# Context transposes for batches 1 to 3 moved from TensorE and PSUM to block loads and VectorE 32x32 transposes

A Trainium2 kernel in raw Bass, reviewed for correctness before it was run.

## The reference

~~~python
import numpy as np
import jax
import jax.numpy as jnp
def _softmax(x, axis=-1):
    return jax.nn.softmax(x, axis=axis)
def _gelu(x):
    return jax.nn.gelu(x, approximate=True)
def _silu(x):
    return jax.nn.silu(x)
def _sigmoid(x):
    return jax.nn.sigmoid(x)
def _layernorm(x, axis=-1, eps=1e-05):
    m = jnp.mean(x, axis=axis, keepdims=True)
    v = jnp.var(x, axis=axis, keepdims=True)
    return (x - m) / jnp.sqrt(v + eps)
def _scatter_add(tgt, idx, src, axis=0):
    return tgt.at[idx].add(src)
def _segment_sum(src, seg, n):
    return jax.ops.segment_sum(src, seg, n)
kernel_name = 'mk_flamingo_gated_d1_seqx_r4_cb415b'
def setup_inputs(seed: int=0):
    np.random.seed(seed)
    _w = jnp.asarray
    def _rec_inputs():
        import jax
        import jax.numpy as jnp
        _rk = jax.random.key(seed)
        x = -0.0003929 + 0.9999 * jax.random.normal(jax.random.fold_in(_rk, 1), (4, 512, 256), jnp.float32)
        _lenS = 512 - jax.random.randint(jax.random.fold_in(_rk, 7), (4,), 0, max(1, 512 // 4) + 1, jnp.int32)
        _lenS2 = 512 - jax.random.randint(jax.random.fold_in(_rk, 8), (4,), 0, max(1, 512 // 4) + 1, jnp.int32)
        _ctx_1024P = jax.random.normal(jax.random.fold_in(_rk, 11), (4, 16, 256), jnp.float32)
        _ctx_1024c = jax.random.dirichlet(jax.random.fold_in(_rk, 511), 0.3 * jnp.ones((16,), jnp.float32), (4, 512))
        _ctx_1024t = jnp.einsum('bsk,bkd->bsd', _ctx_1024c, _ctx_1024P)
        _ctx_1024t = _ctx_1024t * jax.lax.rsqrt(jnp.mean(jnp.square(_ctx_1024t)) + 1e-12) * 0.953939
        ctx_1024 = 2.81802e-05 + 1.00001 * (_ctx_1024t + 0.3 * jax.random.normal(jax.random.fold_in(_rk, 611), (4, 512, 256), jnp.float32))
        _validS = jnp.arange(512)[None, :] < _lenS[:, None]
        _validS2 = jnp.arange(512)[None, :] < _lenS2[:, None]
        _causal = jnp.tril(jnp.ones((512, 512), dtype=bool))
        mask_BxS2_bf1 = jnp.ones((4, 512), dtype=bool)
        _g = jax.random.normal(jax.random.fold_in(_rk, 9001), (2, 1), jnp.float32)
        _g = jnp.sign(_g) * jnp.maximum(jnp.abs(_g), 1.0) + (_g == 0) * 1.0
        g_xattn = _g[0]
        g_ffn = _g[1]
        return (x, ctx_1024, mask_BxS2_bf1, g_xattn, g_ffn)
    x, ctx_1024, mask_BxS2_bf1, g_xattn, g_ffn = _rec_inputs()
    def _L0_xattn_setup():
        import jax, jax.numpy as jnp
        import numpy as np
        B, N, D_MODEL, H, W = (4, 1024, 256, 16, 64)
        D_K = D_MODEL // H
        def _look_around(x, pad_value):
            pad_width = [(0, 0), (1, 0), (0, 0)] + [(0, 0)] * (x.ndim - 3)
            padded = jnp.pad(x, pad_width, constant_values=pad_value)
            return jnp.concatenate([padded[:, :-1], padded[:, 1:]], axis=2)
        def _local_attention(q, k, v, mask):
            b, h, n, d = q.shape
            nw = n // W
            scale = d ** (-0.5)
            bq = (q * scale).reshape(b * h, nw, W, d)
            bk = _look_around(k.reshape(b * h, nw, W, d), 0.0)
            bv = _look_around(v.reshape(b * h, nw, W, d), 0.0)
            pos = jnp.arange(n).reshape(1, nw, W)
            bq_t = pos
            bq_k = _look_around(pos, -1)
            causal = bq_t[..., :, None] >= bq_k[..., None, :]
            valid = (bq_k != -1)[..., None, :]
            kmask = _look_around(mask.reshape(b, nw, W), False)
            kmask = jnp.repeat(kmask, h, axis=0)[:, :, None, :]
            full_mask = causal & valid & kmask
            sim = jnp.einsum('bnid,bnjd->bnij', bq, bk)
            sim = jnp.where(full_mask, sim, jnp.finfo(sim.dtype).min)
            attn = jax.nn.softmax(sim, axis=-1)
            out = jnp.einsum('bnij,bnjd->bnid', attn, bv)
            return out.reshape(b, h, n, d)
        key = jax.random.key(seed)
        ks = jax.random.split(key, 12)
        mk = lambda k, shape: jax.random.normal(k, shape, dtype=jnp.float32)
        inp = {'query': mk(ks[0], (B, N, D_MODEL)), 'key': mk(ks[1], (B, N, D_MODEL)), 'value': mk(ks[2], (B, N, D_MODEL)), 'mask': jnp.ones((B, N), dtype=bool)}
        scale = 0.02
        for i, nm in enumerate(['q', 'k', 'v', 'o']):
            inp[f'W_{nm}'] = mk(ks[3 + 2 * i], (D_MODEL, D_MODEL)) * scale
            inp[f'b_{nm}'] = jnp.zeros((D_MODEL,), dtype=jnp.float32)
        return inp
    _L0_xattn_all = _L0_xattn_setup()
    _L0_xattn_in = {k: v for k, v in _L0_xattn_all.items() if k in ('W_q', 'b_q', 'W_k', 'b_k', 'W_v', 'b_v', 'W_o', 'b_o')}
    del _L0_xattn_all
    def _L0_ffn_setup():
        import jax, jax.numpy as jnp
        import numpy as np
        import math
        D_MODEL = 256
        N_EXPERTS = 16
        D_FF = 1024
        CAP_FACTOR = 1.25
        MIN_CAPACITY = 4
        def _capacity(num_tokens, num_experts):
            cap = math.floor(CAP_FACTOR * num_tokens / num_experts)
            cap += cap % 2
            return max(cap, MIN_CAPACITY)
        def _top1_router(gate_logits, capacity):
            s, e = gate_logits.shape
            probs = jax.nn.softmax(gate_logits, axis=-1)
            top1 = jnp.argmax(gate_logits, axis=-1)
            mask = jax.nn.one_hot(top1, e, dtype=jnp.int32)
            ranks = jnp.cumsum(mask, axis=0) - 1
            mask = mask * (ranks < capacity).astype(jnp.int32)
            rank1 = jnp.sum(mask * ranks, axis=-1)
            ranks_oh = jax.nn.one_hot(rank1, capacity, dtype=probs.dtype)
            weight = mask.astype(probs.dtype) * probs
            combine_weights = weight[:, :, None] * ranks_oh[:, None, :]
            sec_mask = combine_weights > 0
            return (combine_weights, sec_mask)
        key = jax.random.key(seed)
        k1, k2, k3, k4 = jax.random.split(key, 4)
        x = jax.random.normal(k1, (4, 512, D_MODEL), dtype=jnp.float32)
        gate_w = jax.random.normal(k2, (N_EXPERTS, D_MODEL), dtype=jnp.float32) * math.sqrt(0.1 / D_MODEL)
        w1 = jax.random.normal(k3, (N_EXPERTS, D_MODEL, D_FF), dtype=jnp.float32) * (1.0 / math.sqrt(D_MODEL))
        w2 = jax.random.normal(k4, (N_EXPERTS, D_FF, D_MODEL), dtype=jnp.float32) * (1.0 / math.sqrt(D_FF))
        return {'x': x, 'gate_w': gate_w, 'w1': w1, 'w2': w2}
    _L0_ffn_all = _L0_ffn_setup()
    _L0_ffn_in = {k: v for k, v in _L0_ffn_all.items() if k in ('gate_w', 'w1', 'w2')}
    del _L0_ffn_all
    return {'x': x, 'ctx_1024': ctx_1024, 'mask_BxS2_bf1': mask_BxS2_bf1, 'g_xattn': g_xattn, 'g_ffn': g_ffn, 'L0_xattn_W_q': _L0_xattn_in['W_q'], 'L0_xattn_b_q': _L0_xattn_in['b_q'], 'L0_xattn_W_k': _L0_xattn_in['W_k'], 'L0_xattn_b_k': _L0_xattn_in['b_k'], 'L0_xattn_W_v': _L0_xattn_in['W_v'], 'L0_xattn_b_v': _L0_xattn_in['b_v'], 'L0_xattn_W_o': _L0_xattn_in['W_o'], 'L0_xattn_b_o': _L0_xattn_in['b_o'], 'L0_ffn_gate_w': _L0_ffn_in['gate_w'], 'L0_ffn_w1': _L0_ffn_in['w1'], 'L0_ffn_w2': _L0_ffn_in['w2']}
def reference(x, ctx_1024, mask_BxS2_bf1, g_xattn, g_ffn, L0_xattn_W_q, L0_xattn_b_q, L0_xattn_W_k, L0_xattn_b_k, L0_xattn_W_v, L0_xattn_b_v, L0_xattn_W_o, L0_xattn_b_o, L0_ffn_gate_w, L0_ffn_w1, L0_ffn_w2):
    import jax
    import jax.numpy as jnp
    def _L0_xattn_ref(query, key, value, mask, W_q, b_q, W_k, b_k, W_v, b_v, W_o, b_o):
        import jax, jax.numpy as jnp
        import numpy as np
        B, N, D_MODEL, H, W = (4, 1024, 256, 16, 64)
        D_K = D_MODEL // H
        def _look_around(x, pad_value):
            pad_width = [(0, 0), (1, 0), (0, 0)] + [(0, 0)] * (x.ndim - 3)
            padded = jnp.pad(x, pad_width, constant_values=pad_value)
            return jnp.concatenate([padded[:, :-1], padded[:, 1:]], axis=2)
        def _local_attention(q, k, v, mask):
            b, h, n, d = q.shape
            nw = n // W
            scale = d ** (-0.5)
            bq = (q * scale).reshape(b * h, nw, W, d)
            bk = _look_around(k.reshape(b * h, nw, W, d), 0.0)
            bv = _look_around(v.reshape(b * h, nw, W, d), 0.0)
            pos = jnp.arange(n).reshape(1, nw, W)
            bq_t = pos
            bq_k = _look_around(pos, -1)
            causal = bq_t[..., :, None] >= bq_k[..., None, :]
            valid = (bq_k != -1)[..., None, :]
            kmask = _look_around(mask.reshape(b, nw, W), False)
            kmask = jnp.repeat(kmask, h, axis=0)[:, :, None, :]
            full_mask = causal & valid & kmask
            sim = jnp.einsum('bnid,bnjd->bnij', bq, bk)
            sim = jnp.where(full_mask, sim, jnp.finfo(sim.dtype).min)
            attn = jax.nn.softmax(sim, axis=-1)
            out = jnp.einsum('bnij,bnjd->bnid', attn, bv)
            return out.reshape(b, h, n, d)
        b, n, _ = query.shape
        def proj(x, Wm, bias):
            return (x @ Wm.T + bias).reshape(b, n, H, D_K).transpose(0, 2, 1, 3)
        q = proj(query, W_q, b_q)
        k = proj(key, W_k, b_k)
        v = proj(value, W_v, b_v)
        x = _local_attention(q, k, v, mask)
        x = x.transpose(0, 2, 1, 3).reshape(b, n, H * D_K)
        return x @ W_o.T + b_o
    def _L0_ffn_ref(x, gate_w, w1, w2):
        import jax, jax.numpy as jnp
        import numpy as np
        import math
        D_MODEL = 256
        N_EXPERTS = 16
        D_FF = 1024
        CAP_FACTOR = 1.25
        MIN_CAPACITY = 4
        def _capacity(num_tokens, num_experts):
            cap = math.floor(CAP_FACTOR * num_tokens / num_experts)
            cap += cap % 2
            return max(cap, MIN_CAPACITY)
        def _top1_router(gate_logits, capacity):
            s, e = gate_logits.shape
            probs = jax.nn.softmax(gate_logits, axis=-1)
            top1 = jnp.argmax(gate_logits, axis=-1)
            mask = jax.nn.one_hot(top1, e, dtype=jnp.int32)
            ranks = jnp.cumsum(mask, axis=0) - 1
            mask = mask * (ranks < capacity).astype(jnp.int32)
            rank1 = jnp.sum(mask * ranks, axis=-1)
            ranks_oh = jax.nn.one_hot(rank1, capacity, dtype=probs.dtype)
            weight = mask.astype(probs.dtype) * probs
            combine_weights = weight[:, :, None] * ranks_oh[:, None, :]
            sec_mask = combine_weights > 0
            return (combine_weights, sec_mask)
        tokens = x.reshape(-1, D_MODEL)
        s = tokens.shape[0]
        capacity = _capacity(s, N_EXPERTS)
        gate_logits = tokens.astype(jnp.float32) @ gate_w.T
        combine_weights, sec_mask = _top1_router(gate_logits, capacity)
        dispatch = jnp.einsum('sec,sd->ecd', sec_mask.astype(tokens.dtype), tokens)
        h = jax.nn.gelu(jnp.einsum('ecd,edf->ecf', dispatch, w1))
        expert_out = jnp.einsum('ecf,efd->ecd', h, w2)
        out = jnp.einsum('sec,ecd->sd', combine_weights.astype(tokens.dtype), expert_out)
        return out.reshape(x.shape)
    x = x + jnp.tanh(g_xattn[0]) * _L0_xattn_ref(_layernorm(x, axis=-1), ctx_1024, ctx_1024, mask_BxS2_bf1, L0_xattn_W_q, L0_xattn_b_q, L0_xattn_W_k, L0_xattn_b_k, L0_xattn_W_v, L0_xattn_b_v, L0_xattn_W_o, L0_xattn_b_o)
    x = x + jnp.tanh(g_ffn[0]) * _L0_ffn_ref(_layernorm(x, axis=-1), L0_ffn_gate_w, L0_ffn_w1, L0_ffn_w2)
    return x
_drawn_inputs = setup_inputs
def setup_inputs(seed=0):
    import zlib
    import numpy as np
    out = dict(_drawn_inputs(seed))
    spreads = {'L0_xattn_b_q': (0.0, 0.8),
     'L0_xattn_b_k': (0.0, 0.8),
     'L0_xattn_b_v': (0.0, 0.294),
     'L0_xattn_b_o': (0.0, 0.1)}
    factors = {'L0_xattn_W_q': 8.0, 'L0_xattn_W_k': 8.0}
    for name, (base, spread) in spreads.items():
        noise = np.random.default_rng([zlib.crc32(name.encode()), seed]).standard_normal(out[name].shape)
        drawn = base * np.exp(spread * noise) if base else spread * noise
        out[name] = jnp.asarray(drawn.astype(out[name].dtype))
    for name, factor in factors.items():
        out[name] = (out[name] * factor).astype(out[name].dtype)
    return out
~~~

## The kernel before

This version passed the check below.

Parts that the change does not touch are left out, as marked.

~~~python
from contextlib import ExitStack
import concourse.bass as bass
from concourse import mybir
F32 = mybir.dt.float32
BF16 = mybir.dt.bfloat16
U32 = mybir.dt.uint32
ALU = mybir.AluOpType
ACT = mybir.ActivationFunctionType
AX = mybir.AxisListType
P = 128
WINDOW = 64
HEADS = 16
EPS = 1e-5
MASKED = 1e30
DROPPED = 8192.0
NO_TOKEN = 1048576.0
def capacity(tokens, experts):
    cap = int(1.25 * tokens // experts)
    return max(cap + cap % 2, 4)
def flamingo_kernel(nc, x, ctx_in, mask, g_xattn, g_ffn, W_q, b_q, W_k, b_k, W_v, b_v, W_o, b_o,
                    gate_w, w1, w2, out):
    B, S, D = x.shape
    E, _, F = w1.shape
    T = S // P
    KD = D // P
    KF = F // P
    NW = S // WINDOW
    HD = D // HEADS
    HG = P // HD
    PAIRS = HG // 2
    CAP = capacity(B * S, E)
    SR = CAP // 2
    REST = CAP - P
    BLOCK = 32
    ROW = 2 * D + 2
    UNITS = 2 * KD * 4
    CHUNKS = UNITS // 4
    NQ = 4
    assert (T, KD, NW, HG, UNITS) == (4, 2, 8, 8, 16) and REST == 32 and E % NQ == 0 and E > 2 * NQ
    out_rows = out.rearrange("b s d -> (b s) d")
    queue = nc.dram_tensor("expert_queue", (E * CAP, ROW), F32, kind="Internal").ap()
    es = ExitStack()
    with es:
        def sb(name, shape, dt=F32):
            return es.enter_context(nc.sbuf_tensor(name, shape, dt))
        def sem(name):
            return es.enter_context(nc.semaphore(name))
        ident = sb("ident", [P, P])
        idle_rows = sb("idle_rows", [P, 512], BF16)
        head_mask = sb("head_mask", [P, HG])
# ... lines 51 to 72 left out
        mask_next = [sb(f"mask_next{i}", [P, 2, NW // 2, 2 * WINDOW], BF16) for i in range(2)]
        mask_now = sb("mask_now", [P, 2, NW // 2, 2 * WINDOW], BF16)
        w_raw = sb("w_raw", [P, 4, KD, D])
        gate_raw = sb("gate_raw", [E, D])
        wT = sb("wT", [P, 4, KD, D])
        gate_stats = sb("gate_stats", [E, 6])
        gate_mean = sb("gate_mean", [E, 2])
        gateT = sb("gateT", [P, KD, E])
        x_all = sb("x_all", [P, B, T, D])
        ctx_rows = sb("ctx_rows", [P, T, D])
        xn = sb("xn", [P, T, D])
        stats = sb("stats", [P, B, T, 6])
        mean_var = sb("mean_var", [P, B, T, 2])
        var_eps = sb("var_eps", [P, B, T])
        rstd = sb("rstd", [P, B, T])
        xnT = sb("xnT", [P, KD, S])
        ctxT = sb("ctxT", [P, KD, S])
        kT = sb("kT", [P, KD, WINDOW + S])
        q_par = sb("q_par", [P, KD, NW, 2, WINDOW])
        v = sb("v", [P, T, D])
        v_shift = sb("v_shift", [P, T, D])
        NP_ = 8
# ... lines 95 to 98 left out
        NT = 8
# ... lines 100 to 126 left out
        w2_sb = [sb(f"w2_{i}", [P, KF, D]) for i in range(2)]
        q_blocks = [sb(f"q_blocks{i}", [P, CAP // BLOCK, KD * BLOCK]) for i in range(NQ)]
        base = [sb(f"base{i}", [P, 2, ROW - D]) for i in range(NQ)]
        xdT = [sb(f"xdT{i}", [P, KD, CAP]) for i in range(2)]
        hidden = [raw[:, 0:KF * CAP].rearrange("p (k c) -> p k c", c=CAP)
                  for raw in (w_raw[:].rearrange("p w k d -> p (w k d)"), x_all[:].rearrange("p b t d -> p (b t d)"))]
        place = [sb(f"place{i}", [P, 2], U32) for i in range(NQ)]
        bank = [es.enter_context(nc.psum_tensor(f"bank{i}", [P, 512], F32)) for i in range(8)]
        ps_scores, ps_probsT, ps_wide, ps_misc = bank[0:4], bank[4:6], bank[6], bank[7]
        project_home, x1nT_home = (ps_misc, ps_wide), (ps_wide, ps_misc)
        route_home, count_home = ps_wide, ps_wide
        ps_hidden, ps_y, ps_xdT, ps_rest = bank[0:3], bank[3], bank[4], (bank[5], bank[6])
        ps_last = (ps_y, ps_hidden[0])
        pool_waited, dve_waited = sem("pool_waited"), sem("dve_waited")
        x_in = [sem(f"x_in{n}") for n in range(B)]
        x_in_late = sem("x_in_late")
        ctx_in_s, small_in, bias_in, mask_in = sem("ctx_in"), sem("small_in"), sem("bias_in"), sem("mask_in")
        w_in = [sem(f"w_in_{w}") for w in "qkvog"]
        v_shifted = [sem("v_shifted_early"), sem("v_shifted_late")]
# ... lines 146 to 153 left out
        const_step, consts_ready, empty_ready = sem("const_step"), sem("consts_ready"), sem("empty_ready")
        parity_ready, scale_ready = sem("parity_ready"), sem("scale_ready")
        mask_step, mask_ready, mask_set = sem("mask_step"), sem("mask_ready"), sem("mask_set")
        tanh_ready, bias_ready = sem("tanh_ready"), sem("bias_ready")
        pads_ready = sem("pads_ready")
        wT_ready, wT_taken = sem("wT_ready"), [sem(f"wT_taken_{w}") for w in "qkvog"]
        x_stat, x_meanvar, x_eps, x_rstd = sem("x_stat"), sem("x_meanvar"), sem("x_eps"), sem("x_rstd")
        xn_ready, x_based = sem("xn_ready"), sem("x_based")
        xnT_ready, xnT_taken = sem("xnT_ready"), sem("xnT_taken")
        ctxT_ready, ctxT_taken = sem("ctxT_ready"), sem("ctxT_taken")
        q_ready, q_taken = sem("q_ready"), sem("q_taken")
        k_ready, k_taken = sem("k_ready"), sem("k_taken")
        v_ready, v_taken = sem("v_ready"), sem("v_taken")
        scores_ready, scores_taken = sem("scores_ready"), sem("scores_taken")
        exp_done, r_total_ready, probs_ready = sem("exp_done"), sem("r_total_ready"), sem("probs_ready")
        probsT_ready = sem("probsT_ready")
        probsT_taken = [sem("probsT_taken_dve"), sem("probsT_taken_act")]
        att_ready, att_even, att_taken = sem("att_ready"), sem("att_even"), sem("att_taken")
        o_ready, x1_ready = sem("o_ready"), sem("x1_ready")
# ... lines 173 to 190 left out
        def window(n, i):
            half, g, wi = i // 8, i // 4 % 2, i % 4
            if n == LAST and half == 1:
                return wi // 2, 4 + 2 * g + wi % 2
            return g, half * 4 + wi
        M_BANKS = [range(0, 3), range(3, 6), range(6, 8)]
        T_LAG = 3
        RANK_STEPS = 5
        LAST = B - 1
        def att_bank(n, c):
            return {2: bank[0], 3: bank[1]}.get(c, ps_wide) if n == LAST else ps_wide
        def o_bank(n, m):
            if n == LAST:
                return (ps_wide, ps_wide, bank[5])[m]
            if n == LAST - 1:
                return (ps_misc, ps_wide)[m]
            return project_home[m]
        def x1nT_bank(n, m):
            if n == LAST:
                return (bank[2], bank[0], bank[1])[m]
            if n == LAST - 1:
                return (ps_wide, ps_wide)[m]
            return x1nT_home[m]
        def logits_bank(n):
            if n == LAST:
                return bank[3]
            return ps_misc if n == LAST - 1 else route_home
        def counts_bank(n):
            return ps_misc if n >= LAST - 1 else count_home
        def part(n, k):
            return (range(0, 2), range(2, 3), range(3, 4))[k] if n == LAST else range(2 * k, 2 * k + 2)
        def att_views(n, c):
            half, g = c // 2, c % 2
            if n == LAST and half == 1:
                src = att_bank(n, c)[:].rearrange("p (g w e q) -> p g w e q", g=2, w=2, e=2)
                dst = attT[:, :, c * P:(c + 1) * P].rearrange("p g (w q) -> p g w q", q=WINDOW)
                return dst, src[:, :, :, 0], src[:, :, :, 1]
            src = att_bank(n, c)[:].rearrange("p (w e q) -> p w e q", w=4, e=2)
            dst = attT[:, g, half * 4 * WINDOW:(half + 1) * 4 * WINDOW].rearrange("p (w q) -> p w q", q=WINDOW)
            return dst, src[:, :, 0], src[:, :, 1]
        def part_of(n, t):
            return max(t - 1, 0) if n == LAST else t // 2
        block = es.enter_context(nc.Block(no_gpsimd_drain=True))
        @block.sync
        def _(sp):
            def load_ctx(n):
                if n > 0:
                    sp.wait_ge(ctxT_ready, value(n - 1, 2, 2))
                sp.dma_start(ctx_rows[:], ctx_in[n].rearrange("(t p) d -> p t d", p=P)).then_inc(ctx_in_s, 16)
            def shift_v(n, m):
                sp.wait_ge(v_taken, value(n, 2, m + 1))
                first, t0, t1 = max(2 * m, 1), 2 * m, 2 * m + 2
                sp.dma_start(v_shift[WINDOW:P, t0:t1, :], v[0:WINDOW, t0:t1, :]).then_inc(v_shifted[m], 16)
                sp.dma_start(v_shift[0:WINDOW, first:t1, :], v[WINDOW:P, first - 1:t1 - 1, :]).then_inc(v_shifted[m], 16)
            def store_x1(n):
                sp.wait_ge(x1_ready, value(n, 2, 2 if n < LAST else 3))
                sp.dma_start(out[n].rearrange("(t p) d -> p t d", p=P), rows[n % 2][:, :, D:2 * D]).then_inc(x1_out[n % 2], 16)
            def load_w1(e, i):
                sp.dma_start(w1_sb[i][:], w1[e].rearrange("(p k) f -> p k f", k=KD)).then_inc(w1_in[i], 16)
            def load_w2(e, i):
                sp.dma_start(w2_sb[i][:], w2[e].rearrange("(k p) d -> p k d", p=P)).then_inc(w2_in[i], 16)
            def load_rows(e, i, quarters=range(P // BLOCK)):
                for j in quarters:
                    sp.dma_start(q_blocks[i][j * BLOCK:(j + 1) * BLOCK],
                                 queue[bass.ts(e, CAP), j * KD * BLOCK:(j + 1) * KD * BLOCK
                                       ].rearrange("(s r) c -> r s c", r=BLOCK)).then_inc(rows_in[i], 16)
            def load_base(e, i):
                mine = queue[bass.ts(e, CAP), D:ROW]
                sp.dma_start(base[i][:, 0], mine[0:P]).then_inc(base_in[i], 16)
                sp.dma_start(base[i][0:REST, 1], mine[P:CAP]).then_inc(base_in[i], 16)
            def load_w(i, w):
                sp.dma_start(w_raw[:, i], w.rearrange("(t p) d -> p t d", p=P)).then_inc(w_in[i], 16)
            def load_x(n, t0, t1, loaded_sem):
                sp.dma_start(x_all[:, n, t0:t1], x[n].rearrange("(t p) d -> p t d", p=P)[:, t0:t1]
                             ).then_inc(loaded_sem, 16)
            load_x(0, 0, T // 2, x_in[0])
            load_x(0, T // 2, T, x_in_late)
            load_ctx(0)
            for i, b in enumerate((b_q, b_k)):
                sp.dma_start(bias_qk_raw[:, i], b.rearrange("(g p) -> p g", p=P),
                             allow_slow_non_contiguous=True).then_inc(bias_in, 16)
            sp.dma_start(mask_u8[:], mask.partition_broadcast(P)).then_inc(mask_in, 16)
            load_w(2, W_v)
            sp.dma_start(gates[:, 0:1], g_xattn.partition_broadcast(P)).then_inc(small_in, 16)
            sp.dma_start(gates[:, 1:2], g_ffn.partition_broadcast(P)).then_inc(small_in, 16)
            sp.dma_start(bias_v[:], b_v.partition_broadcast(P)).then_inc(small_in, 16)
            sp.dma_start(bias_o[:], b_o.partition_broadcast(P)).then_inc(small_in, 16)
            load_x(1, 0, T, x_in[1])
            load_w(3, W_o)
            sp.dma_start(gate_raw[:], gate_w).then_inc(w_in[4], 16)
            for n in range(2, B):
                load_x(n, 0, T, x_in[n])
            for b in range(B):
                if b < LAST:
                    load_ctx(b + 1)
                shift_v(b, 0)
                if b == LAST:
                    for sent in scattered:
                        sp.wait_ge(sent, 16 * T)
                    load_rows(0, 0)
                shift_v(b, 1)
                if b == 0:
                    sp.wait_ge(empty_ready, 2)
                    sp.dma_start(queue.rearrange("(s p) c -> p s c", p=P),
                                 empty_row[:].unsqueeze(1).to_broadcast([P, E * CAP // P, ROW])).then_inc(prefilled, 16)
                if 1 <= b <= 2:
                    load_w1(b - 1, b - 1)
                    load_w2(b - 1, b - 1)
                if b > 0:
                    store_x1(b - 1)
            store_x1(LAST)
            for sent in scattered:
                sp.wait_ge(sent, 16 * T * B // 2)
            load_rows(1, 1, range(0, 2))
            sp.wait_ge(xdT_ready, 1)
            load_base(0, 0)
            load_base(1, 1)
            sp.wait_ge(hidden_ready, 3)
            load_w1(2, 0)
            for e in (2, 3):
# ... lines 311 to 318 left out
            def reload(turn, i, early, late):
                e = NQ * turn + i
                gone = (turn, 0) if i == 2 else (turn - 1, 2)
                if not (early and i == 0) and not (late and i == 2):
                    reload_rows(gone[0], gone[1])
# ... lines 324 to 349 left out
        def _(pool):
# ... lines 351 to 446 left out
            def scatter(n, t):
# ... lines 448 to 453 left out
                else:
                    pool.wait_ge(last_weights_ready, 2)
                pool.wait_ge(x1n_ready, value(n, 2, 2 if n < LAST else part_of(n, t) + 1))
                if n == LAST - 1:
                    pool.wait_ge(rows_in[0], 16 * (P // BLOCK))
                pool.sem_inc(pool_waited, 1)
                pool.indirect_dma_start(out=queue, out_offset=bass.IndirectOffsetOnAxis(ap=slot[n % 2][:, t:t + 1], axis=0),
# ... lines 461 to 553 left out
        def _(act):
            def load_w(i, w):
                act.dma_start(w_raw[:, i], w.rearrange("(t p) d -> p t d", p=P)).then_inc(w_in[i], 16)
            load_w(0, W_q)
            load_w(1, W_k)
            def take_wT(i, step, ps):
                act.wait_ge(wT_ready, step)
                act.activation(wT[:, i], ps[:].rearrange("p (k d) -> p k d", k=KD), ACT.Copy).then_inc(wT_taken[i], 1)
            def take_xnT(n, k, ps):
                if not 0 <= n < B:
                    return
                act.wait_ge(xnT_ready, value(n, 2, k + 1))
                act.activation(xnT[:, k], ps[:], ACT.Copy).then_inc(xnT_taken, 1)
            def take_q(n, g, ps):
                if not 0 <= n < B:
                    return
                act.wait_ge(q_ready, value(n, 2, g + 1))
                if n > 0:
                    act.wait_ge(scores_ready, value(n - 1, CHUNKS, 3 + g))
                for e in range(2):
                    last = act.activation(q_par[:, g, :, e, :], ps[:].rearrange("p (w q) -> p w q", q=WINDOW), ACT.Identity,
                                          bias=bias_q[:, e, g:g + 1], scale=scale_q[:, e:e + 1])
                last.then_inc(q_taken, 1)
            def take_ctxT(n, k, ps):
                if not 0 <= n < B:
                    return
                act.wait_ge(ctxT_ready, value(n, 2, k + 1))
                act.wait_ge(v_ready, value(n - 1, 2, 2))
                act.activation(ctxT[:, k], ps[:], ACT.Copy).then_inc(ctxT_taken, 1)
            def take_k(n, g, ps):
                if not 0 <= n < B:
                    return
                act.wait_ge(k_ready, value(n, 2, g + 1))
                if n > 0:
                    act.wait_ge(scores_ready, value(n - 1, CHUNKS, 3 + g))
                act.activation(kT[:, g, WINDOW:], ps[:], ACT.Identity,
                               bias=bias_qk_raw[:, 1, g:g + 1]).then_inc(k_taken, 1)
            def exp(n, i):
# ... lines 592 to 598 left out
            def take_probsT(n, i, side=1):
# ... lines 600 to 606 left out
                act.activation(probsT[:, i % NT], ps_probsT[i % 2][:].rearrange("p (j q) -> p j q", j=PAIRS),
                               ACT.Copy).then_inc(probsT_taken[side], 1)
            def take_x1nT(n, m):
                if not 0 <= n < B:
# ... lines 611 to 613 left out
                act.activation(x1nT[:, :, ts[0] * P:(ts[-1] + 1) * P],
                               x1nT_bank(n, m)[:, 0:KD * len(ts) * P].rearrange("p (k t) -> p k t", k=KD),
                               ACT.Copy).then_inc(x1nT_taken, 1)
            def exp_logits(n):
                if not 0 <= n < B:
# ... lines 619 to 643 left out
            def take_even_att(n, c):
                act.wait_ge(att_ready, value(n, CHUNKS, c + 1))
                act.wait_ge(o_ready, value(n - 1, 2, c // 2 + 1))
                dst, even, _ = att_views(n, c)
                act.activation(dst, even, ACT.Copy, scale=parity_mask[:, 0:1]).then_inc(att_even, 1)
            def take_x1nT_or_gate(n, ps):
                if n < 0:
                    act.wait_ge(wT_ready, 5)
                    act.activation(gateT[:], ps[:, 0:KD * E].rearrange("p (k e) -> p k e", e=E), ACT.Copy
                                   ).then_inc(wT_taken[4], 1)
                take_x1nT(n, 1)
            take_wT(0, 1, bank[4])
            take_wT(1, 2, bank[5])
            for k in range(KD):
                take_xnT(0, k, bank[6 + k])
            act.wait_ge(bias_in, 2 * 16)
            act.wait_ge(scale_ready, 3)
            take_k(0, 0, bank[3])
            take_q(0, 0, bank[2])
            take_wT(2, 3, bank[4])
            act.wait_ge(small_in, 4 * 16)
            act.activation(tanh_g[:], gates[:], ACT.Tanh).then_inc(tanh_ready, 1)
            for b in range(LAST):
                exp(b, 0)
                exp(b, 1)
                take_k(b, 1, ps_wide)
                take_q(b, 1, ps_misc)
                take_probsT(b - 1, 13)
                exp(b, 2)
                exp(b, 3)
                take_probsT(b - 1, 15)
                exp(b, 4)
                exp(b, 5)
                take_probsT(b, 1)
                exp(b, 6)
                exp(b, 7)
                take_xnT(b + 1, 0, ps_misc)
                take_probsT(b, 3)
                take_x1nT(b - 1, 0)
                exp(b, 8)
                take_ctxT(b + 1, 0, ps_wide)
                exp(b, 9)
                take_ctxT(b + 1, 1, ps_wide)
                take_probsT(b, 5)
                take_xnT(b + 1, 1, ps_misc)
                exp(b, 10)
                take_x1nT_or_gate(b - 1, ps_misc)
                exp(b, 11)
                take_q(b + 1, 0, ps_misc)
                take_probsT(b, 7)
                exp(b, 12)
                exp_logits(b - 1)
                exp(b, 13)
                take_k(b + 1, 0, ps_misc)
                take_probsT(b, 9)
                exp(b, 14)
# ... lines 700 to 702 left out
            exp(LAST, 1)
            take_k(LAST, 1, ps_wide)
            exp(LAST, 2)
            take_q(LAST, 1, ps_misc)
            take_probsT(LAST - 1, 13)
            exp(LAST, 3)
# ... lines 709 to 754 left out
            for sent in scattered:
                act.wait_ge(sent, 16 * T * B // 2)
            for j in range(2, P // BLOCK):
                act.dma_start(q_blocks[1][j * BLOCK:(j + 1) * BLOCK],
                              queue[bass.ts(1, CAP), j * KD * BLOCK:(j + 1) * KD * BLOCK
                                    ].rearrange("(s r) c -> r s c", r=BLOCK)).then_inc(rows_in[1], 16)
            gelu(1, 1, True)
            with act.Fori(1, E // 2) as turn:
# ... lines 763 to 765 left out
        def _(dve):
# ... lines 767 to 780 left out
                if not 0 <= n < B:
                    return
                dve.wait_ge(x_rstd, n + 1)
                if n > 0:
                    dve.wait_ge(xnT_ready, value(n - 1, 2, 2))
                for t in range(T):
                    last = dve.tensor_scalar(xn[:, t], x_all[:, n, t], mean_var[:, n, t, 0:1], rstd[:, n, t:t + 1],
                                             ALU.subtract, ALU.mult)
                last.then_inc(xn_ready, 1)
            def mask_set_of(n):
                if not 0 <= n < B:
                    return
                dve.wait_ge(mask_ready, value(n, 2, 2))
                if n > 0:
                    dve.wait_ge(scores_taken, value(n - 1, UNITS, UNITS))
                dve.tensor_scalar(mask_now[:], mask_next[n % 2][:], -MASKED, MASKED, ALU.mult, ALU.add).then_inc(mask_set, 1)
                dve.wait_ge(mask_set, n + 1)
            def take_v(n, m, ps):
                if not 0 <= n < B:
                    return
                dve.wait_ge(v_ready, value(n, 2, m + 1))
                if n > 0:
                    dve.wait_ge(att_ready, value(n - 1, CHUNKS, 2 * (m + 1)))
                    for part in v_shifted:
                        dve.wait_ge(part, 32 * n)
                dve.tensor_tensor(v[:, 2 * m:2 * m + 2], ps[:].rearrange("p (t d) -> p t d", d=D),
                                  bias_v[:].unsqueeze(1).to_broadcast([P, 2, D]), ALU.add).then_inc(v_taken, 1)
            def low_of(n, i):
                if not 0 <= n < B:
# ... lines 810 to 991 left out
            for k in range(KD):
                dve.wait_ge(ctxT_ready, k + 1)
                dve.tensor_copy(ctxT[:, k], bank[k][:]).then_inc(ctxT_taken, 1)
            dve.wait_ge(parity_ready, 1)
            dve.tensor_scalar(scale_q[:], parity_mask[:], -float(HD) ** -0.5, None, ALU.mult).then_inc(scale_ready, 1)
# ... lines 997 to 1011 left out
            for b in range(LAST):
# ... lines 1013 to 1022 left out
                take_att(b - 1, 3)
                take_v(b, 0, ps_misc)
                r_total_of(b, 4)
                take_probsT(b, 0)
# ... lines 1027 to 1029 left out
                if b == 0:
                    centre_gate()
                x1_or_W_o(b - 1, ps_wide)
                take_probsT(b, 2)
                low_of(b, 9)
                r_total_of(b, 7)
                low_of(b, 10)
                take_v(b, 1, ps_misc)
                low_of(b, 11)
                r_total_of(b, 8)
                take_probsT(b, 4)
                low_of(b, 12)
                low_of(b, 13)
                r_total_of(b, 9)
                take_att(b, 0)
                x_stats(b + 3)
                x_norm(b + 2)
                r_total_of(b, 10)
                take_probsT(b, 6)
                r_total_of(b, 11)
                low_of(b, 14)
                choose(b - 1)
                low_of(b, 15)
                r_total_of(b, 12)
                take_probsT(b, 8)
                weights_of(b - 1)
                take_att(b, 1)
                r_total_of(b, 13)
                mask_set_of(b + 1)
# ... lines 1059 to 1079 left out
            take_probsT(LAST, 0)
            take_v(LAST, 0, ps_misc)
            r_total_of(LAST, 4)
            take_att(LAST - 1, 3)
# ... lines 1084 to 1130 left out
            def turn_queued_xd():
                dve.wait_ge(rows_in[0], 16 * (P // BLOCK))
                turn_rows(0).then_inc(queued_turned, 1)
            def take_first_xd():
# ... lines 1135 to 1139 left out
            def turn_xd(turn, i, first):
                e = NQ * turn + i
                dve.wait_ge(rows_in[i], 16 * (P // BLOCK) * turn + 16 * (P // BLOCK))
                if not first:
                    dve.wait_ge(hidden_ready, 3 * e - 3)
# ... lines 1145 to 1170 left out
            def pair(turn, i, early, late):
# ... lines 1172 to 1180 left out
                if not (late and i == 2):
                    ahead = (turn, 2) if i == 0 else (turn + 1, 0)
                    for k in range(2):
                        turn_xd(ahead[0], ahead[1] + k, False)
# ... lines 1185 to 1191 left out
                if late and i == 2:
                    take_last_y(e + 1, i + 1)
                else:
                    take_y(e + 1, i + 1)
            turn_queued_xd()
# ... lines 1197 to 1204 left out
        @block.tensor
        def _(pe):
            def keep_warm(ps, times):
                for _ in range(times):
                    pe.matmul(ps[:], idle_rows[:, 0:P], idle_rows[:], start=True, stop=True)
            def wT_of(i, ps):
                pe.wait_ge(w_in[i], 16)
                for k in range(KD):
                    for d in range(KD):
                        last = pe.transpose(ps[:, k * D + d * P:k * D + (d + 1) * P],
                                            w_raw[:, i, d, k * P:(k + 1) * P], ident[:])
                last.then_inc(wT_ready, 1)
            def gateT_of(ps):
                pe.wait_ge(gate_centred, 1)
                for k in range(KD):
                    last = pe.transpose(ps[:, k * E:(k + 1) * E], gate_raw[:, k * P:(k + 1) * P], ident[0:E, 0:E])
                last.then_inc(wT_ready, 1)
            def xnT_of(n, k, ps):
                if not 0 <= n < B:
                    return
                pe.wait_ge(xn_ready, n + 1)
                for t in range(T):
                    last = pe.transpose(ps[:, t * P:(t + 1) * P], xn[:, t, k * P:(k + 1) * P], ident[:])
                last.then_inc(xnT_ready, 1)
            def ctxT_of(n, k, ps):
                if not 0 <= n < B:
                    return
                pe.wait_ge(ctx_in_s, 16 * (n + 1))
                for t in range(T):
                    last = pe.transpose(ps[:, t * P:(t + 1) * P], ctx_rows[:, t, k * P:(k + 1) * P], ident[:])
                last.then_inc(ctxT_ready, 1)
            def q_of(n, g, ps):
                if not 0 <= n < B:
                    return
                pe.wait_ge(xnT_taken, value(n, 2, 2))
                if n == 0 and g == 0:
                    pe.wait_ge(wT_taken[0], 1)
                for k in range(KD):
                    last = pe.matmul(ps[:], wT[:, 0, k, g * P:(g + 1) * P], xnT[:, k], start=(k == 0),
                                     stop=(k == KD - 1))
                last.then_inc(q_ready, 1)
            def k_of(n, g, ps):
                if not 0 <= n < B:
                    return
                pe.wait_ge(ctxT_taken, value(n, 2, 2))
                if n == 0 and g == 0:
                    pe.wait_ge(wT_taken[1], 1)
                for k in range(KD):
                    last = pe.matmul(ps[:], wT[:, 1, k, g * P:(g + 1) * P], ctxT[:, k], start=(k == 0),
                                     stop=(k == KD - 1))
                last.then_inc(k_ready, 1)
            def v_of(n, m, ps):
                if not 0 <= n < B:
                    return
                if n == 0 and m == 0:
                    pe.wait_ge(wT_taken[2], 1)
                for t in range(2 * m, 2 * m + 2):
                    for k in range(KD):
                        last = pe.matmul(ps[:, t % 2 * D:(t % 2 + 1) * D], ctxT[:, k, t * P:(t + 1) * P],
                                         wT[:, 2, k], start=(k == 0), stop=(k == KD - 1))
                last.then_inc(v_ready, 1)
            def scores(n, c):
                if not 0 <= n < B:
                    return
# ... lines 1269 to 1275 left out
                for wi in range(4):
                    g, w = window(n, 4 * c + wi)
                    for j in range(PAIRS):
                        rows_j = slice(32 * j, 32 * (j + 1))
                        last = pe.matmul(ps_scores[j][:, wi * P:(wi + 1) * P],
                                         q_par[rows_j, g, w].rearrange("p e q -> p (e q)"),
# ... lines 1282 to 1292 left out
            def attend(n, c):
# ... lines 1294 to 1296 left out
                for copied in probsT_taken:
                    pe.wait_ge(copied, value(n, UNITS // 2, 2 * c + 2))
                pe.wait_ge(v_taken, value(n, 2, half + 1))
                pe.wait_ge(v_shifted[half], 32 * (n + 1))
                if n == LAST and half == 1:
                    pe.wait_ge(scores_taken, B * UNITS)
# ... lines 1303 to 1315 left out
            def project(n, m):
                if not 0 <= n < B:
                    return
                ts = part(n, m)
                pe.wait_ge(att_taken, value(n, CHUNKS, CHUNKS // 2 * (m + 1) if n < LAST else m + 2))
                if n == 0 and m == 0:
                    pe.wait_ge(wT_taken[3], 1)
# ... lines 1323 to 1385 left out
                x1nT_of(n, 1)
            pe.wait_ge(idle_ready, 1)
            keep_warm(bank[3], 7)
            pe.wait_ge(consts_ready, 1)
            wT_of(0, bank[4])
            keep_warm(bank[3], 2)
            wT_of(1, bank[5])
            keep_warm(bank[3], 3)
            for k in range(KD):
                ctxT_of(0, k, bank[k])
            keep_warm(bank[3], 3)
            for k in range(KD):
                xnT_of(0, k, bank[6 + k])
            keep_warm(bank[3], 2)
            k_of(0, 0, bank[3])
            q_of(0, 0, bank[2])
            pe.wait_ge(wT_taken[0], 1)
            wT_of(2, bank[4])
            pe.wait_ge(pads_ready, 2)
            scores(0, 0)
            k_of(0, 1, ps_wide)
            q_of(0, 1, ps_misc)
            for b in range(LAST):
                first = b == 0
                if not first:
                    pe.wait_ge(k_taken, value(b, 2, 2))
                    attend(b - 1, 2)
                scores(b, 1)
                probsT_of(b - 1, 14)
                probsT_of(b - 1, 15)
                pe.wait_ge(q_taken, value(b, 2, 2))
                v_of(b, 0, ps_misc)
                if not first:
                    pe.wait_ge(att_taken, value(b - 1, 4, 3))
                    attend(b - 1, 3)
                probsT_of(b, 0)
                probsT_of(b, 1)
                scores(b, 2)
                if first:
                    pe.wait_ge(k_taken, value(b, 2, 2))
                else:
                    pe.wait_ge(att_taken, value(b - 1, 4, 4))
                project_or_W_o(b - 1, ps_wide)
                probsT_of(b, 2)
                pe.wait_ge(v_taken, value(b, 2, 1))
                xnT_of(b + 1, 0, ps_misc)
                probsT_of(b, 3)
                if not first:
                    pe.wait_ge(x1_ready, value(b - 1, 2, 2))
                    x1nT_of(b - 1, 0)
                pe.wait_ge(xnT_taken, value(b + 1, 2, 1))
                v_of(b, 1, ps_misc)
                if first:
                    pe.wait_ge(wT_taken[3], 1)
                else:
                    pe.wait_ge(x1nT_taken, value(b - 1, 2, 1))
                ctxT_of(b + 1, 0, ps_wide)
                probsT_of(b, 4)
                probsT_of(b, 5)
                pe.wait_ge(ctxT_taken, value(b + 1, 2, 1))
                ctxT_of(b + 1, 1, ps_wide)
                pe.wait_ge(v_taken, value(b, 2, 2))
                xnT_of(b + 1, 1, ps_misc)
                scores(b, 3)
                pe.wait_ge(ctxT_taken, value(b + 1, 2, 2))
                attend(b, 0)
                pe.wait_ge(xnT_taken, value(b + 1, 2, 2))
                x1nT_or_gate(b - 1, ps_misc)
                probsT_of(b, 6)
                probsT_of(b, 7)
                if first:
                    pe.wait_ge(wT_taken[4], 1)
                else:
                    pe.wait_ge(x1nT_taken, value(b - 1, 2, 2))
                q_of(b + 1, 0, ps_misc)
                if not first:
                    pe.wait_ge(att_taken, value(b, 4, 1))
                    route(b - 1)
                pe.wait_ge(q_taken, value(b + 1, 2, 1))
                k_of(b + 1, 0, ps_misc)
                probsT_of(b, 8)
                probsT_of(b, 9)
                if first:
                    pe.wait_ge(att_taken, value(b, 4, 1))
                else:
                    pe.wait_ge(logits_taken, value(b - 1, 1, 1))
                attend(b, 1)
                scores(b + 1, 0)
                probsT_of(b, 10)
                if not first:
# ... lines 1476 to 1480 left out
                if first:
                    pe.wait_ge(att_taken, value(b, 4, 2))
                else:
                    pe.wait_ge(counts_taken, value(b - 1, 1, 1))
                k_of(b + 1, 1, ps_wide)
                pe.wait_ge(x1_ready, value(b, 2, 1))
                q_of(b + 1, 1, ps_misc)
# ... lines 1488 to 1506 left out
            probsT_of(LAST, 3)
            pe.wait_ge(v_taken, value(LAST, 2, 1))
            v_of(LAST, 1, ps_misc)
            probsT_of(LAST, 4)
# ... lines 1511 to 1521 left out
            probsT_of(LAST, 9)
            pe.wait_ge(v_taken, value(LAST, 2, 2))
            route(LAST - 1)
            probsT_of(LAST, 10)
# ... lines 1526 to 1643 left out
_INS = ['x', 'ctx_1024', 'mask_BxS2_bf1', 'g_xattn', 'g_ffn', 'L0_xattn_W_q', 'L0_xattn_b_q', 'L0_xattn_W_k',
        'L0_xattn_b_k', 'L0_xattn_W_v', 'L0_xattn_b_v', 'L0_xattn_W_o', 'L0_xattn_b_o', 'L0_ffn_gate_w',
        'L0_ffn_w1', 'L0_ffn_w2']
_OUTS = [((4, 512, 256), 'float32')]
def kernel(**inputs):
# ... lines 1649 to 1654 left out
    for name in _INS:
# ... lines 1656 to 1659 left out
        args.append(nc.dram_tensor(f"in_{name}_dram", a.shape, _mybir.dt.from_np(a.dtype), kind="ExternalInput").ap())
    for i, (shape, dtype) in enumerate(_OUTS):
        dt = _mybir.dt.from_np(_np.dtype(dtype))
        args.append(nc.dram_tensor(f"out_{i}_dram", shape, dt, kind="ExternalOutput").ap())
# ... lines 1664 to 1668 left out
~~~

## The change

The change takes the transpose of the later context batches off TensorE, ScalarE and the shared bank `ps_wide`. Four DMAs load each context as 32-row blocks, 64 columns per partition quadrant. VectorE then turns the blocks straight into `ctxT` in two halves per batch. A partition of `ctxT` now holds features 2p and 2p+1, so the first context and the transposes of `W_k` and `W_v` use the same even/odd order. The next context load is issued as soon as the previous one has been turned.

~~~diff
--- before.py
+++ after.py
@@ -78,9 +78,10 @@
         gate_stats = sb("gate_stats", [E, 6])
         gate_mean = sb("gate_mean", [E, 2])
         gateT = sb("gateT", [P, KD, E])
         x_all = sb("x_all", [P, B, T, D])
-        ctx_rows = sb("ctx_rows", [P, T, D])
+        ctx_blocks = sb("ctx_blocks", [P, S // BLOCK, KD * BLOCK])
+        first_ctx = ctx_blocks[:].rearrange("p s c -> p (s c)").rearrange("p (t d) -> p t d", d=D)
         xn = sb("xn", [P, T, D])
         stats = sb("stats", [P, B, T, 6])
         mean_var = sb("mean_var", [P, B, T, 2])
         var_eps = sb("var_eps", [P, B, T])
@@ -159,9 +160,9 @@
         wT_ready, wT_taken = sem("wT_ready"), [sem(f"wT_taken_{w}") for w in "qkvog"]
         x_stat, x_meanvar, x_eps, x_rstd = sem("x_stat"), sem("x_meanvar"), sem("x_eps"), sem("x_rstd")
         xn_ready, x_based = sem("xn_ready"), sem("x_based")
         xnT_ready, xnT_taken = sem("xnT_ready"), sem("xnT_taken")
-        ctxT_ready, ctxT_taken = sem("ctxT_ready"), sem("ctxT_taken")
+        ctxT_ready, ctxT_taken, ctxT_turned = sem("ctxT_ready"), sem("ctxT_taken"), sem("ctxT_turned")
         q_ready, q_taken = sem("q_ready"), sem("q_taken")
         k_ready, k_taken = sem("k_ready"), sem("k_taken")
         v_ready, v_taken = sem("v_ready"), sem("v_taken")
         scores_ready, scores_taken = sem("scores_ready"), sem("scores_taken")
@@ -232,12 +233,21 @@
             return max(t - 1, 0) if n == LAST else t // 2
         block = es.enter_context(nc.Block(no_gpsimd_drain=True))
         @block.sync
         def _(sp):
+            def load_first_ctx():
+                sp.dma_start(first_ctx, ctx_in[0].rearrange("(t p) d -> p t d", p=P)).then_inc(ctx_in_s, 16)
             def load_ctx(n):
-                if n > 0:
-                    sp.wait_ge(ctxT_ready, value(n - 1, 2, 2))
-                sp.dma_start(ctx_rows[:], ctx_in[n].rearrange("(t p) d -> p t d", p=P)).then_inc(ctx_in_s, 16)
+                if not 0 <= n < B:
+                    return
+                if n == 1:
+                    sp.wait_ge(ctxT_ready, 2)
+                else:
+                    sp.wait_ge(ctxT_turned, value(n - 2, 2, 2))
+                for j in range(P // BLOCK):
+                    sp.dma_start(ctx_blocks[j * BLOCK:(j + 1) * BLOCK],
+                                 ctx_in[n, :, j * KD * BLOCK:(j + 1) * KD * BLOCK].rearrange("(s r) c -> r s c", r=BLOCK)
+                                 ).then_inc(ctx_in_s, 16)
             def shift_v(n, m):
                 sp.wait_ge(v_taken, value(n, 2, m + 1))
                 first, t0, t1 = max(2 * m, 1), 2 * m, 2 * m + 2
                 sp.dma_start(v_shift[WINDOW:P, t0:t1, :], v[0:WINDOW, t0:t1, :]).then_inc(v_shifted[m], 16)
@@ -264,9 +274,9 @@
                 sp.dma_start(x_all[:, n, t0:t1], x[n].rearrange("(t p) d -> p t d", p=P)[:, t0:t1]
                              ).then_inc(loaded_sem, 16)
             load_x(0, 0, T // 2, x_in[0])
             load_x(0, T // 2, T, x_in_late)
-            load_ctx(0)
+            load_first_ctx()
             for i, b in enumerate((b_q, b_k)):
                 sp.dma_start(bias_qk_raw[:, i], b.rearrange("(g p) -> p g", p=P),
                              allow_slow_non_contiguous=True).then_inc(bias_in, 16)
             sp.dma_start(mask_u8[:], mask.partition_broadcast(P)).then_inc(mask_in, 16)
@@ -279,11 +289,10 @@
             load_w(3, W_o)
             sp.dma_start(gate_raw[:], gate_w).then_inc(w_in[4], 16)
             for n in range(2, B):
                 load_x(n, 0, T, x_in[n])
+            load_ctx(1)
             for b in range(B):
-                if b < LAST:
-                    load_ctx(b + 1)
                 shift_v(b, 0)
                 if b == LAST:
                     for sent in scattered:
                         sp.wait_ge(sent, 16 * T)
@@ -297,8 +306,9 @@
                     load_w1(b - 1, b - 1)
                     load_w2(b - 1, b - 1)
                 if b > 0:
                     store_x1(b - 1)
+                load_ctx(b + 2)
             store_x1(LAST)
             for sent in scattered:
                 sp.wait_ge(sent, 16 * T * B // 2)
             load_rows(1, 1, range(0, 2))
@@ -573,14 +583,8 @@
                 for e in range(2):
                     last = act.activation(q_par[:, g, :, e, :], ps[:].rearrange("p (w q) -> p w q", q=WINDOW), ACT.Identity,
                                           bias=bias_q[:, e, g:g + 1], scale=scale_q[:, e:e + 1])
                 last.then_inc(q_taken, 1)
-            def take_ctxT(n, k, ps):
-                if not 0 <= n < B:
-                    return
-                act.wait_ge(ctxT_ready, value(n, 2, k + 1))
-                act.wait_ge(v_ready, value(n - 1, 2, 2))
-                act.activation(ctxT[:, k], ps[:], ACT.Copy).then_inc(ctxT_taken, 1)
             def take_k(n, g, ps):
                 if not 0 <= n < B:
                     return
                 act.wait_ge(k_ready, value(n, 2, g + 1))
@@ -680,11 +684,9 @@
                 take_xnT(b + 1, 0, ps_misc)
                 take_probsT(b, 3)
                 take_x1nT(b - 1, 0)
                 exp(b, 8)
-                take_ctxT(b + 1, 0, ps_wide)
                 exp(b, 9)
-                take_ctxT(b + 1, 1, ps_wide)
                 take_probsT(b, 5)
                 take_xnT(b + 1, 1, ps_misc)
                 exp(b, 10)
                 take_x1nT_or_gate(b - 1, ps_misc)
@@ -786,8 +788,16 @@
                 for t in range(T):
                     last = dve.tensor_scalar(xn[:, t], x_all[:, n, t], mean_var[:, n, t, 0:1], rstd[:, n, t:t + 1],
                                              ALU.subtract, ALU.mult)
                 last.then_inc(xn_ready, 1)
+            def turn_ctx(n, half):
+                if not 0 <= n < B:
+                    return
+                dve.wait_ge(ctx_in_s, 16 + 16 * (P // BLOCK) * n)
+                dve.wait_ge(v_ready, value(n - 1, 2, 2))
+                blocks = slice(half * (S // BLOCK // 2), (half + 1) * (S // BLOCK // 2))
+                dve.transpose(ctxT[:, :, half * (S // 2):(half + 1) * (S // 2)].rearrange("p k (s r) -> p s k r", r=BLOCK),
+                              ctx_blocks[:, blocks].rearrange("p s (r k) -> p s k r", k=KD)).then_inc(ctxT_turned, 1)
             def mask_set_of(n):
                 if not 0 <= n < B:
                     return
                 dve.wait_ge(mask_ready, value(n, 2, 2))
@@ -1037,16 +1047,18 @@
                 take_v(b, 1, ps_misc)
                 low_of(b, 11)
                 r_total_of(b, 8)
                 take_probsT(b, 4)
+                turn_ctx(b + 1, 0)
                 low_of(b, 12)
                 low_of(b, 13)
                 r_total_of(b, 9)
                 take_att(b, 0)
                 x_stats(b + 3)
                 x_norm(b + 2)
                 r_total_of(b, 10)
                 take_probsT(b, 6)
+                turn_ctx(b + 1, 1)
                 r_total_of(b, 11)
                 low_of(b, 14)
                 choose(b - 1)
                 low_of(b, 15)
@@ -1210,10 +1222,12 @@
             def wT_of(i, ps):
                 pe.wait_ge(w_in[i], 16)
                 for k in range(KD):
                     for d in range(KD):
-                        last = pe.transpose(ps[:, k * D + d * P:k * D + (d + 1) * P],
-                                            w_raw[:, i, d, k * P:(k + 1) * P], ident[:])
+                        cols = w_raw[:, i, d, k * P:(k + 1) * P]
+                        if i in (1, 2):
+                            cols = w_raw[:, i, d].rearrange("p (m k) -> p k m", k=KD)[:, k]
+                        last = pe.transpose(ps[:, k * D + d * P:k * D + (d + 1) * P], cols, ident[:])
                 last.then_inc(wT_ready, 1)
             def gateT_of(ps):
                 pe.wait_ge(gate_centred, 1)
                 for k in range(KD):
@@ -1225,14 +1239,13 @@
                 pe.wait_ge(xn_ready, n + 1)
                 for t in range(T):
                     last = pe.transpose(ps[:, t * P:(t + 1) * P], xn[:, t, k * P:(k + 1) * P], ident[:])
                 last.then_inc(xnT_ready, 1)
-            def ctxT_of(n, k, ps):
-                if not 0 <= n < B:
-                    return
-                pe.wait_ge(ctx_in_s, 16 * (n + 1))
+            def first_ctxT_of(k, ps):
+                pe.wait_ge(ctx_in_s, 16)
                 for t in range(T):
-                    last = pe.transpose(ps[:, t * P:(t + 1) * P], ctx_rows[:, t, k * P:(k + 1) * P], ident[:])
+                    last = pe.transpose(ps[:, t * P:(t + 1) * P],
+                                        first_ctx[:, t].rearrange("p (m k) -> p k m", k=KD)[:, k], ident[:])
                 last.then_inc(ctxT_ready, 1)
             def q_of(n, g, ps):
                 if not 0 <= n < B:
                     return
@@ -1245,9 +1258,12 @@
                 last.then_inc(q_ready, 1)
             def k_of(n, g, ps):
                 if not 0 <= n < B:
                     return
-                pe.wait_ge(ctxT_taken, value(n, 2, 2))
+                if n == 0:
+                    pe.wait_ge(ctxT_taken, 2)
+                else:
+                    pe.wait_ge(ctxT_turned, value(n - 1, 2, 2))
                 if n == 0 and g == 0:
                     pe.wait_ge(wT_taken[1], 1)
                 for k in range(KD):
                     last = pe.matmul(ps[:], wT[:, 1, k, g * P:(g + 1) * P], ctxT[:, k], start=(k == 0),
@@ -1391,9 +1407,9 @@
             keep_warm(bank[3], 2)
             wT_of(1, bank[5])
             keep_warm(bank[3], 3)
             for k in range(KD):
-                ctxT_of(0, k, bank[k])
+                first_ctxT_of(k, bank[k])
             keep_warm(bank[3], 3)
             for k in range(KD):
                 xnT_of(0, k, bank[6 + k])
             keep_warm(bank[3], 2)
@@ -1434,21 +1450,17 @@
                     pe.wait_ge(x1_ready, value(b - 1, 2, 2))
                     x1nT_of(b - 1, 0)
                 pe.wait_ge(xnT_taken, value(b + 1, 2, 1))
                 v_of(b, 1, ps_misc)
+                probsT_of(b, 4)
+                probsT_of(b, 5)
+                pe.wait_ge(v_taken, value(b, 2, 2))
+                xnT_of(b + 1, 1, ps_misc)
+                scores(b, 3)
                 if first:
                     pe.wait_ge(wT_taken[3], 1)
                 else:
                     pe.wait_ge(x1nT_taken, value(b - 1, 2, 1))
-                ctxT_of(b + 1, 0, ps_wide)
-                probsT_of(b, 4)
-                probsT_of(b, 5)
-                pe.wait_ge(ctxT_taken, value(b + 1, 2, 1))
-                ctxT_of(b + 1, 1, ps_wide)
-                pe.wait_ge(v_taken, value(b, 2, 2))
-                xnT_of(b + 1, 1, ps_misc)
-                scores(b, 3)
-                pe.wait_ge(ctxT_taken, value(b + 1, 2, 2))
                 attend(b, 0)
                 pe.wait_ge(xnT_taken, value(b + 1, 2, 2))
                 x1nT_or_gate(b - 1, ps_misc)
                 probsT_of(b, 6)
~~~

## The check

The check is the build for the chip, then a run in the instruction-level simulator with its race detector on. The run must end, and the outputs must be finite and agree with the reference within bounds. The ways it can end:

A. it passes
B. a data race: two accesses to the same memory (SBUF, PSUM or DRAM) that nothing orders, a PSUM bank conflict among them
C. a semaphore race: a wait that different increments can meet, or an increment or clear that is not ordered with a wait and can change what the wait sees
D. deadlock or hang: instructions wait on each other for ever, whether the build finds the cycle, the simulator stops, or the run times out
E. NaN or inf turns up in an output or on the way
F. wrong values: finite, but they differ from the reference by more than the check allows
G. a read of memory that was never written or still holds another tile's data, or an access out of bounds
H. the build refuses the kernel: no space, an operand or instruction that the hardware rules do not allow, or a check of the builder such as low-precision accumulation
I. the chip stops the program with an error

## The review, before the run

**Layout (the place that deserves the least trust).**
- The DMA puts `ctx[n, 32s+r, 64j+c]` at partition 32j+r, block s, column c.
- The transpose reads `"p s (r k) -> p s k r"`, so c = 2r'+k. Each 32x32 block gives partition 32j+r', column q the value `ctx[n, 32s+q, 64j+2r'+k]`.
- With p = 32j+r' the feature is 2p+k. The output view `"p k (s r) -> p s k r"` stores it at `ctxT[p, k, 32s+q]`.
- `first_ctxT_of` picks columns with `"p (m k) -> p k m"` and index k, which is also feature 2m+k.
- `wT_of` does the same for `i in (1, 2)`, which are `W_k` and `W_v`, the only weights contracted with `ctxT`. `W_q` and `W_o` keep the old order.
- The contraction is therefore a permuted sum over the same 256 features. Only fp32 rounding order changes.
- Both transpose operands have three free dims of 8, 2 and 32. The `q_blocks` load uses the same block layout for the experts.

**`ctx_blocks`.**
- It has the same 4 KiB per partition as `ctx_rows`.
- The first load raises `ctx_in_s` to 16, and PE waits for 16.
- `load_ctx(1)` waits for `ctxT_ready` 2, which follows both PE read passes. No later increment can meet the PE wait.
- Four DMAs add 64 per batch, giving 80, 144 and 208. `turn_ctx` waits for `16 + 16 * (P // BLOCK) * n`, the same three numbers.
- `load_ctx(2)` waits for `ctxT_turned` 2 and `load_ctx(3)` waits for 4. Each load starts only after both halves of the previous batch are read.
- All 128 partitions, 16 blocks and 64 columns are written before the read.

**`ctxT`.**
- Readers are `k_of` and `v_of`, both on PE. `v_of(n-1, 1)` is the last reader of batch n-1, and `turn_ctx` waits for `v_ready` at `value(n - 1, 2, 2)`.
- `k_of(n)` waits for `ctxT_turned` at `value(n - 1, 2, 2)`, which is 2, 4 and 6. `v_of(n)` follows in PE order.
- VectorE writes after its own earlier writes are ordered through PE and `v_ready`.
- `ctxT_taken` now gets only the two initial VectorE increments, and `k_of(0)` waits for 2.

**`ps_wide`.**
- With the two transposes gone, the bank goes from `x1nT_of(b-1, 0)` to `attend(b, 0)`. For b = 0 it goes from the `W_o` transpose to `attend(0, 0)`.
- The moved waits on `x1nT_taken` and `wT_taken[3]` stand directly before `attend(b, 0)`.
- Between the old and new wait positions PE touches only the probsT banks, `ps_misc` and the score banks.

**Ordering that the removed waits gave for free.**
- ScalarE loses its waits on `ctxT_ready` and `v_ready`. `take_probsT(b, 3)` before `exp(b, 8)` already proves the earlier PE reads, and `take_probsT(b, 5)` and `take_xnT(b+1, 1)` follow.
- PE loses its waits on ScalarE's copies. The operations after them have their own waits on `probsT_taken`, `xnT_taken` and `q_taken`. The bodies of `exp` and `probsT_of` are not shown, so a small risk of a race remains.

**Deadlock.**
- `load_ctx(b + 2)` at the end of SP's trip b waits for `turn_ctx(b+1, 1)`. That turn needs a load already issued, `v_of(b, 1)`, and earlier PE and ScalarE work of trip b.
- Of the two shifts in SP's trip b, `attend(b, 0)` needs only `shift_v(b, 0)`, which SP issued earlier.
- `k_of(b+1, 0)` waits for the second half, which VectorE reaches after `take_probsT(b, 6)`. PE issued that transpose before `k_of`. `take_att(b, 1)` comes later on VectorE.
- `low_of(b, 12)` needs `scores(b, 3)`, which does not wait for the context.
- No cycle appears in trips 0, 1 or 2, and `load_ctx(4)` and `load_ctx(5)` return at once.

**Numerics.** Rounding order could flip a top-1 choice only on a gap near 1e-6, which is unlikely over 2048 tokens.

Chances: A 0.86, B 0.05, C 0.01, D 0.03, E 0.005, F 0.025, G 0.005, H 0.01, I 0.005.

Forecast: A.

## The result

The version passed the check. It also gave the right result on a Trainium2 chip.

## Why

Both the check and a run on the chip passed, so the places below are confirmed together. No run was made with any one of them taken out; every slip named here is not run.

**Feature order.** The block load puts column 64j+c of context row 32s+r at partition 32j+r, block s. The transpose reads `"p s (r k) -> p s k r"`, so partition p of `ctxT` holds features 2p+k in plane k. Three other places must use the same order. `first_ctxT_of` takes `"p (m k) -> p k m"` of the first context. `if i in (1, 2):` does so for `W_k` and `W_v`. `W_q` and `W_o` are not contracted with `ctxT` and keep the old order. Had the condition named only one of the two weights, the other product would have paired unlike features and given finite wrong values. The VectorE skill page says its transpose works in 32×32 blocks only. The load supplies the movement between blocks, by placing each group of 64 columns in its own 32 partitions.

**Load counts.** The first load brings `ctx_in_s` to 16, and each later batch adds 4·16 = 64. `turn_ctx` waits for `16 + 16 * (P // BLOCK) * n`: 80, 144 and 208. The old form, 16·(n+1), would ask for 32 in batch 1. That is 48 short, so the transpose could have read blocks still in flight. The next batch's loads cannot fill the count early, because `load_ctx` first waits for the previous turn.

**Reuse of `ctx_blocks`.** `load_ctx(1)` waits for `ctxT_ready` 2, which follows both TensorE passes over `first_ctx`. The next two loads wait for `value(n - 2, 2, 2)`, which is 2 and 4 if `value` counts increments per batch, as its uses suggest. That means both halves have been turned. A wait for one half would have let the DMA overwrite blocks that VectorE still had to read.

**Reuse of `ctxT`.** There is only one copy. `turn_ctx` waits for `dve.wait_ge(v_ready, value(n - 1, 2, 2))`, and `v_of(n-1, 1)` is TensorE's last read of the old batch. In the other direction, `k_of` waits for `value(n - 1, 2, 2)` on `ctxT_turned`. `v_of` has no such wait, but follows `k_of` in TensorE's program.

**`ps_wide`.** The waits on `wT_taken[3]` and `x1nT_taken` used to stand before the first context transpose. They now stand directly before `attend(b, 0)`, the next writer of the bank. The calls moved ahead of them are `probsT_of`, `xnT_of` and `scores`. They write `ps_probsT`, `ps_misc` and `ps_scores`. Had the wait on `x1nT_taken` been deleted with the transposes, no printed line would have kept `attend` from writing the bank while ScalarE's `take_x1nT(b - 1, 0)`, which follows `take_probsT(b, 3)`, was still emptying it.

**Progress.** In VectorE's trip b, `turn_ctx(b + 1, 1)` stands after `take_probsT(b, 6)`. TensorE issues `probsT_of(b, 6)` before `k_of(b + 1, 0)`, which waits for that turn. SP waits for the turn only at the end of its trip b, after both `shift_v` calls. No ring closes.

**Not settled.** The definition of `value` and the bodies of `exp` and `probsT_of` are left out. Whether any other access relied on the removed ScalarE and TensorE waits cannot be read from the lines printed; the race detector found none.

## On a chip

A simulator pass leaves real DMA arrival times open: the DMA skill page says that only the full increment shows all data landed, and here four DMAs share `ctx_in_s`, which the code covers by waiting for the whole total before the next loads go out. The chip run gave the right result, so nothing visible was left over for the inputs used; nothing shown speaks of other inputs.

## The review in hindsight

The review was right. The deciding step was the layout derivation, which followed the load, the transpose view, `first_ctxT_of` and `wT_of` to the same feature 2p+k and concluded "The contraction is therefore a permuted sum over the same 256 features". The second was the count "giving 80, 144 and 208" against the wait in `turn_ctx`.

It also placed the moved waits "directly before `attend(b, 0)`" and listed the banks touched in between, which closed the likeliest race.

One step was looser than the rest. "`take_probsT(b, 3)` before `exp(b, 8)` already proves the earlier PE reads" does not name which reads were meant. The review marked the remaining doubt itself with "a small risk of a race remains", and it rests on lines that are left out.

## What to carry to other kernels

When a change permutes the contraction axis of one matmul operand, list every tensor contracted with it and every path that fills it, including a separate first-trip path, and check that all of them take the same order and that a tensor contracted with another operand still matches that operand's order. When one load becomes several on the same semaphore, work out the total for each trip and check that the next loads cannot start before the wait has been met. When a step that used a PSUM bank is removed, find the bank's next writer and check that the wait for its last reader still stands before it.
